# A change to a kernel

A Trainium2 kernel in raw Bass. Each change is traced through the code before it is run; then its result is given, and at the end why.

## The inputs

From the reference program:

~~~python
kernel_name = 'mk_xattn_ffn_d1_seqx_r4_355d5a'
~~~

The reference program's inputs, by name, type and shape:

~~~text
x: float32 [32, 128, 256]
ctx_1024: float32 [32, 128, 256]
L0_xattn_Wq: float32 [256, 256]
L0_xattn_bq: float32 [256]
L0_xattn_Wk: float32 [256, 256]
L0_xattn_bk: float32 [256]
L0_xattn_Wv: float32 [256, 256]
L0_xattn_bv: float32 [256]
L0_xattn_Wo: float32 [256, 256]
L0_xattn_bo: float32 [256]
L0_xattn_alpha: float32 [1, 16, 1, 1]
L0_ffn_Wr: float32 [256, 8]
L0_ffn_W1: float32 [8, 256, 1024]
L0_ffn_b1: float32 [8, 1024]
L0_ffn_W2: float32 [8, 1024, 256]
L0_ffn_b2: float32 [8, 256]
~~~

## The kernel

This version passes the check below. Parts that the changes do not touch are left out, as marked.

~~~python
from contextlib import ExitStack
import numpy as np
import concourse.bass as bass
from concourse import mybir
F32, BF16, F16, I32 = mybir.dt.float32, mybir.dt.bfloat16, mybir.dt.float16, mybir.dt.int32
ALU, ACT, AX = mybir.AluOpType, mybir.ActivationFunctionType, mybir.AxisListType
P = 128
NB, D, NH, DK = 32, 256, 16, 16
NP = NB // 2
T = NB * P
DC = D // P
NE, H = 8, 1024
# ... lines 13 to 15 left out
SLOT = TWO * P
NSLOT = 2 * T // SLOT + NE - 1
REGION = T + SLOT
REC = D + NE + 1
NSPLIT = 3
STRIP = 32
RROWS = NSPLIT * STRIP
VC = 32
X_SCALE = 2.0 ** 11
QK_SCALE = 2.0 ** 12
ONE = 1 << 23
# ... lines 27 to 33 stand in the diff
    "act_tanh": ["th0", "t20", "th1", "t21", "th2", "t22", "th3", "t23"],
    "dve_max": ["tw0", "tm0", "tw1", "tm1", "tw2", "tm2", "tw3", "tm3"],
    "pool_max": ["mh0", "ml0", "mh1", "ml1", "mh2", "ml2", "mh3", "ml3"],
    "pe_turn": ["ta0", "tt0", "ta1", "tt1", "ta2", "tt2", "ta3", "tt3"],
    "act_exp": ["ex00", "ex01", "ex10", "ex11", "ex20", "ex21", "ex30", "ex31"],
    "pe_values": ["pv0", "pv1", "pv2", "pv3"],
    "pe_first0": ["xct0", "qk0", "v0"],
    "pe_first1": ["xct1", "qk1", "v1"],
    "pe_stack0": ["stq0", "stk0"],
    "pe_stack1": ["stq1", "stk1"],
    "dve_second0": ["x10", "lm0ve"],
    "dve_second1": ["x11", "lm1ve"],
# ... lines 46 to 59 stand in the diff
    sems = {}
    def sig(event):
        name = PLACE[event][0] if event in PLACE else event
        if name not in sems:
            sems[name] = ctx.enter_context(nc.semaphore(name))
        return sems[name]
    def at(event, count):
        _, i, m = PLACE.get(event, ("", 0, 1))
        return sig(event), (count - 1) * m + i + 1
    def dma(event, count):
        return sig(event), 16 * count
# ... lines 71 to 75 left out
    xrec_d = nc.dram_tensor("xrec", [NE * REGION + SLOT, REC], I32).ap()
    w2s_d = nc.dram_tensor("w2s", [NE, P, 2 * HC * D], F16).ap()
    def alloc(stack, name, shape, dt):
        return stack.enter_context(nc.sbuf_tensor(name, shape, dt))
    def bank(name, shape, dt):
        return ctx.enter_context(nc.psum_tensor(name, shape, dt))
# ... lines 82 to 88 left out
    acc_cnt = alloc(ctx, "acc_cnt", [P, NE], BF16)
    ebase = alloc(ctx, "ebase", [P, 4, NE], F32)
    cnt_f = alloc(ctx, "cnt_f", [P, NE], F32)
    ones_b = alloc(ctx, "ones_b", [P, P], BF16)
# ... lines 93 to 114 left out
    def turn(what, p):
        return gen[place[what, p] % 3]
# ... lines 117 to 123 left out
    with ExitStack() as a:
# ... lines 125 to 127 left out
        wo_sb = alloc(a, "wo_sb", [P, DC, D], F32)
        wr_sb = alloc(a, "wr_sb", [P, DC, NE], F32)
        bqk = alloc(a, "bqk", [RROWS, 2 * D], F32)
        bqt = alloc(a, "bqt", [RROWS, 2 * D], BF16)
        bqp = alloc(a, "bqp", [RROWS, 2 * D], BF16)
# ... lines 133 to 138 stand in the diff
        arec = alloc(a, "arec", [P, 1], I32)
        escale = alloc(a, "escale", [P, 1], F32)
# ... lines 141 to 154 left out
        wdg = alloc(a, "wdg", [P, P], F32)
        wkk = alloc(a, "wkk", [P, 1], I32)
        wsc = alloc(a, "wsc", [P, 1], I32)
        wcl = alloc(a, "wcl", [P, 1], F32)
        pair = lambda name, shape, dt: [alloc(a, f"{name}{b}", shape, dt) for b in range(2)]
# ... lines 160 to 179 left out
        mhl = pair("mhl", [P, 2, 8], BF16)
        negb = alloc(a, "negb", [P, P], BF16)
        pt = pair("pt", [P, 2, 512], F32)
        osb = alloc(a, "osb", [P, 512], F32)
# ... lines 184 to 190 stand in the diff
        rec = pair("rec", [P, 4, REC], I32)
        r = {k: alloc(a, f"r_{k}", [P, 4, NE], F32)
             for k in ("l", "q", "eq", "v", "oh1", "oh2", "w1", "w2", "pos", "m1", "m2")}
        rs = {k: alloc(a, f"rs_{k}", [P, 4], F32)
              for k in ("l1", "l2", "d", "e", "vm", "sm", "v1", "v2", "pos1", "pos2")}
        hot = alloc(a, "hot", [P, 4, NE], BF16)
        acc2 = alloc(a, "acc2", [P, 4, NE], BF16)
        idx = alloc(a, "idx", [P, 2, 4], I32)
# ... lines 199 to 207 left out
        def sync_program(sp):
            for dst, src in ((wq_sb, wq), (wk_sb, wk), (wv_sb, wv), (wo_sb, wo), (wr_sb, wr)):
                sp.dma_start(dst[:, :, :], src.rearrange("(k q) n -> q k n", q=P)).then_inc(sig("set_w"), 16)
            sp.dma_start(b1r[:, :], b1.rearrange("e (m q) -> (e m) q", q=P)).then_inc(sig("set_w"), 16)
            def load(b, p):
                row = (2 * p + b) * P
                if p:
                    sp.wait_ge(*at(f"xn{b}", p))
                sp.dma_start(xin[b][:, :], x[row:row + P, :]).then_inc(sig(f"ldx{b}"), 16)
                if p >= 2:
                    sp.wait_ge(*at(f"v{b}", p - 1))
# ... lines 219 to 225 stand in the diff
                if p:
                    sp.wait_ge(*at("wlo", p))
                if p < NE:
                    src = w1[p:p + 1, :, :].rearrange("o (k q) h -> q (o k) h", q=P)
                else:
                    src = w2[p - NE:p - NE + 1, :, :].rearrange("o (k q) h -> q (o k) h", q=P)
                sp.dma_start(wl[:, :].rearrange("q (k h) -> q k h", k=DC if p < NE else HC), src).then_inc(sig("ldw"), 16)
            def store_x1(b, p):
                sp.wait_ge(*at(f"x1{b}", p + 1))
                row = (2 * p + b) * P
                sp.dma_start(out[row:row + P, :], x1[b][:, :]).then_inc(sig(f"stx{b}"), 16)
            def flat_rows(p):
                for b in range(2):
                    sp.wait_ge(*at(f"rowk{b}", p + 1))
                    if p:
                        sp.wait_ge(*at(f"su{2 * b + 1}", p))
                    for s in range(NSPLIT):
                        dst = uk[b][RROWS + s:RROWS + s + 1, :].rearrange("o (j k) -> o j k", k=P)
                        sp.dma_start(dst, kbr[b][s * STRIP:s * STRIP + NH, :]).then_inc(sig(f"flat{b}"), 16)
            def store_w2(p):
# ... lines 246 to 270 stand in the diff
                        sp.dma_start(xrec_d[row:row + P, :], padrec[:, :]).then_inc(sig("set_pad"), 16)
                    sp.wait_ge(*at("set_dve", 1))
                    sp.dma_start(out[T:T + P, :], zrow[:, :]).then_inc(sig("set_pad"), 16)
            sp.wait_ge(*at("cnt_i", 1))
            for e in range(0, NE, 2):
                row = sp.value_load(cnt_i[0:1, e:e + 1], min_val=0, max_val=T)
                sp.dma_start(xrec_d[bass.ds(row + e * REGION, SLOT), :].rearrange("(i q) w -> q i w", q=P),
                             padrec[:, :].unsqueeze(1).to_broadcast([P, TWO, REC])).then_inc(sig("pad_sp"), 16)
            sp.wait_ge(*dma("pad_sp", NE // 2))
            for b in range(2):
                sp.wait_ge(*dma(f"stx{b}", NP))
            sp.wait_ge(*dma("stw", NE))
            sp.wait_ge(*dma("set_pad", TWO + 1))
        def tensor_program(pe):
            pe.wait_ge(*at("set_pool", 2))
            pe.wait_ge(*dma("set_w", 6))
            pe.transpose(gen[0][:, 0:NE * HC], b1r[:, :], idf[0:NE * HC, 0:NE * HC]).then_inc(sig("set_bt"), 1)
            pe.wait_ge(*dma("set_v", 5))
# ... lines 289 to 295 left out
            for k in range(DC):
                ins = pe.matmul(gen[1][:, 0:D], bv_wide[:, k, :], wo_sb[:, k, :], start=(k == 0), stop=(k == DC - 1))
# ... lines 298 to 304 stand in the diff
                for k in range(DC):
                    ins = pe.transpose(g[:, k * P:(k + 1) * P], xn[b][:, k * P:(k + 1) * P], idf[:, :])
                ins.then_inc(sig(f"xct{b}"), 1)
            def project(b, p):
# ... lines 309 to 313 left out
                pe.wait_ge(*dma(f"ldc{b}_{p % 2}", p // 2 + 1))
# ... lines 315 to 321 left out
            def rows(p):
                pe.wait_ge(*at("parts", p + 1))
                gb = pe_turn(pe, "rows_t", p)[:, :].bitcast(BF16)
                for b in range(2):
                    for i in range(2):
                        o = (2 * b + i) * P
                        ins = pe.transpose(gb[0:RROWS, o:o + P], ar[:, b, i, :], idb[:, :])
                ins.then_inc(sig("rows_t"), 1)
            def stack(b, p):
# ... lines 331 to 343 left out
            def factors(n, p):
                b, h = divmod(n, 2)
                pe.wait_ge(*at(f"rowq{b}", p + 1))
                pe.wait_ge(*dma(f"flat{b}", NSPLIT * (p + 1)))
# ... lines 348 to 354 left out
            def scores(n, p):
# ... lines 356 to 366 left out
            def turned(n, i, p):
# ... lines 368 to 381 left out
            def values(n, p):
# ... lines 383 to 394 left out
            def heads_back(b, p):
                g = pe_turn(pe, f"ob{b}", p)
                pe.wait_ge(*at("osb", 2 * p + b + 1))
                for q in range(4):
                    ins = pe.transpose(g[:, q * P:(q + 1) * P], osb[:, q * P:(q + 1) * P], idf[:, :])
                ins.then_inc(sig("ob"), 1)
            def turn_on(b, p):
                g = pe_turn(pe, f"oc{b}", p)
                pe.wait_ge(*at("on", 2 * p + b + 1))
                for k in range(DC):
                    ins = pe.transpose(g[:, k * P:(k + 1) * P], on[:, k * P:(k + 1) * P], idf[:, :])
# ... lines 406 to 414 stand in the diff
                pe.wait_ge(*at(f"y{b}", p + 1))
                for k in range(DC):
                    ins = pe.transpose(g[:, k * P:(k + 1) * P], xn2[b][:, k * P:(k + 1) * P], idf[:, :])
                ins.then_inc(sig(f"xu{b}"), 1)
            def logits(b, p):
                g = pe_turn(pe, f"lg{b}", p)
                pe.wait_ge(*at("xue", 2 * p + b + 1))
                for k in range(DC):
                    ins = pe.matmul(g[:, 0:NE], xn2t[:, k, :], wr_sb[:, k, :], start=(k == 0), stop=(k == DC - 1))
                ins.then_inc(sig("lg"), 1)
            def ranks(p):
                g = pe_turn(pe, "rank", p)
                pe.wait_ge(*at("racc", p // 2 + 1))
                pe.matmul(g[:, 0:4 * NE], lstrict[:, :], hot[:, :, :].rearrange("p b e -> p (b e)"), start=True, stop=False)
                pe.matmul(g[:, 0:4 * NE], ones_b[:, :], acc2[:, :, :].rearrange("p b e -> p (b e)"),
                          start=False, stop=True).then_inc(sig("rank"), 1)
            def weight_products(p):
                pe.wait_ge(*dma("ldw", p + 1))
# ... lines 433 to 437 left out
                ins.then_inc(sig("wgr"), 1)
            def weight_sum(p):
                g = pe_turn(pe, "wsum", p)
                pe.wait_ge(*at("wss", p + 1))
# ... lines 442 to 517 stand in the diff
        def scalar_program(act):
            for dst, src, n in ((bqk[:, 0:D], bq, RROWS), (bqk[:, D:2 * D], bk, RROWS), (bv_sb[:, :], bv, P),
                                (bo_sb[:, :], bo, P), (al[:, :], alpha, P)):
                act.dma_start(dst, src.partition_broadcast(n)).then_inc(sig("set_v"), 16)
            act.wait_ge(*at("set_pool", 2))
            for b in range(2):
                for i in range(b == 0, NSPLIT):
                    act.dma_start(uk[b][i * STRIP:(i + 1) * STRIP, :], uk[0][0:STRIP, :]).then_inc(sig("set_uk"), 16)
            act.wait_ge(*at("set_a", 6))
            def x_turned(b, p):
                act.wait_ge(*at(f"xct{b}", p + 1))
                if p:
                    act.wait_ge(*at(f"qk{b}", p))
                act.activation(xct[b][:, :, :], turn(f"xct{b}", p)[:, 0:D].rearrange("p (a t) -> p a t", t=P),
                               ACT.Copy).then_inc(sig(f"xce{b}"), 1)
# ... lines 533 to 553 left out
            def stack(b, p):
                act.wait_ge(*at(f"stq{b}", p + 1))
                if p:
                    act.wait_ge(*at(f"su{2 * b + 1}", p))
                act.activation(qt[b][:, :, :], turn(f"qte{b}", p)[:, 0:2 * P].rearrange("p (j t) -> p j t", t=P),
                               ACT.Copy).then_inc(sig(f"qte{b}"), 1)
                act.wait_ge(*at(f"stk{b}", p + 1))
                act.activation(kt[b][:, :, :, :].rearrange("p k o t -> p (k o t)"), turn(f"kte{b}", p)[:, :],
                               ACT.Copy).then_inc(sig(f"kte{b}"), 1)
            def factors(n, p):
                h = n % 2
                act.wait_ge(*at(f"u{n}", p + 1))
                if n >= 2 or p:
                    act.wait_ge(*at(f"tw{n ^ 2}", p + 1 if n >= 2 else p))
                act.activation(th[h][:, :], u_ps[:, :], ACT.Tanh, scale=0.5).then_inc(sig(f"th{n}"), 1)
                act.wait_ge(*at(f"th{n}", p + 1))
                act.activation(th[h][:, :], th[h][:, :], ACT.Square).then_inc(sig(f"t2{n}"), 1)
            def turned(n, i, p):
                act.wait_ge(*at(f"tt{n}" if i else f"ta{n}", p + 1))
                if n >= 2 or p:
                    act.wait_ge(*at(f"pv{n ^ 2}", p + 1 if n >= 2 else p))
                act.activation(pt[n % 2][:, i, :], turn(f"ex{n}{i}", p)[:, :], ACT.Exp,
                               scale=escale[:, :]).then_inc(sig(f"ex{n}{i}"), 1)
            def heads_out(b, p):
                act.wait_ge(*at(f"pv{2 * b + 1}", p + 1))
                if 2 * p + b:
                    act.wait_ge(*at("ob", 2 * p + b))
                act.activation(osb[:, :], pv_ps[:, :], ACT.Copy).then_inc(sig("osb"), 1)
            def o_turned(b, p):
                act.wait_ge(*at("oc", 2 * p + b + 1))
                if 2 * p + b:
                    act.wait_ge(*at("wo", 2 * p + b))
                act.activation(ot[:, :, :], turn(f"oc{b}", p)[:, 0:D].rearrange("p (k t) -> p k t", t=P),
                               ACT.Copy).then_inc(sig("ote"), 1)
            def record_high(b, p):
                if p >= 4:
                    act.wait_ge(*dma("scat", 8 * (p // 2 - 1)))
                act.wait_ge(*at(f"y{b}", p + 1))
                act.activation(rec[p // 2 % 2][:, 2 * (p % 2) + b, :].bitcast(F16)[:, 0:D], xn2[b][:, :], ACT.Copy).then_inc(sig(f"rh{b}"), 1)
# ... lines 593 to 595 left out
                act.activation(xn2t[:, :, :], turn(f"xu{b}", p)[:, 0:D].rearrange("p (k t) -> p k t", t=P),
                               ACT.Copy).then_inc(sig("xue"), 1)
            def route_exp(p):
                act.wait_ge(*at("rd", p // 2 + 1))
                act.activation(rs["e"][:, :], rs["d"][:, :], ACT.Exp).then_inc(sig("re"), 1)
            def weight_high(p):
                act.wait_ge(*at("wsc", p + 1))
                if p > NE:
# ... lines 604 to 659 stand in the diff
                act.dma_start(xrec_d[bass.ds(row + e * REGION, SLOT), :].rearrange("(i q) w -> q i w", q=P),
                              padrec[:, :].unsqueeze(1).to_broadcast([P, TWO, REC])).then_inc(sig("pad_act"), 16)
            act.wait_ge(*dma("pad_act", NE // 2))
        def vector_program(dve):
            steps = 0
            def step(ins):
                nonlocal steps
                steps += 1
                ins.then_inc(sig("own"), 1)
                dve.wait_ge(sig("own"), steps)
# ... lines 670 to 689 left out
            dve.wait_ge(*dma("set_v", 5))
# ... lines 691 to 702 left out
            dve.memset(signs[:, NH:2 * NH], -1.0)
# ... lines 704 to 709 stand in the diff
                row = slice(i * STRIP, i * STRIP + 1)
                dve.tensor_copy(bqt[:, :], bqk[:, :]).then_inc(sig("set_p"), 1)
                dve.wait_ge(*at("set_p", 2 * i + 2))
                dve.tensor_copy(bqp[row, :], bqt[row, :])
                dve.tensor_tensor(bqk[:, :], bqk[:, :], bqt[:, :], ALU.subtract).then_inc(sig("set_p"), 1)
# ... lines 715 to 722 left out
            dve.tensor_reduce(b1ss[:, :], b1q[:, :, :], AX.X, ALU.add).then_inc(sig("set_b"), 1)
# ... lines 724 to 729 stand in the diff
            exponent(b1ss[:, :], kb[:, :])
# ... lines 731 to 742 left out
            def means(b, p):
                dve.wait_ge(*dma(f"ldx{b}", p + 1))
                if p:
                    dve.wait_ge(*at(f"xn{b}", p))
                statistics(xin[b][:, :], b, "ln")
# ... lines 748 to 761 left out
            def logarithms(p):
# ... lines 763 to 769 left out
                if p:
                    dve.wait_ge(*at("rows_t", p))
# ... lines 772 to 780 left out
            def unit_coefficients(p):
# ... lines 782 to 790 left out
            def rows(p):
                gb = turn("rows_t", p)[:, :].bitcast(BF16)
                dve.wait_ge(*at("rows_t", p + 1))
                for b in range(2):
                    if p:
                        dve.wait_ge(*at(f"su{2 * b + 1}", p))
                    dve.tensor_copy(aq[b][0:RROWS, :], gb[0:RROWS, 2 * b * P:(2 * b + 1) * P]).then_inc(sig(f"rowq{b}"), 1)
                    if p:
                        dve.wait_ge(*dma(f"flat{b}", NSPLIT * p))
                    dve.tensor_copy(kbr[b][:, :], gb[0:RROWS, (2 * b + 1) * P:(2 * b + 2) * P]).then_inc(sig(f"rowk{b}"), 1)
            def scores(n, p):
# ... lines 802 to 814 left out
            def heads_back(b, p):
# ... lines 816 to 822 left out
                for h in range(2):
                    ins = dve.tensor_tensor(
                        on[:, h * P:(h + 1) * P].rearrange("p (a j d) -> p a j d", a=4, d=DK),
                        g[:, :, 2 * h:2 * h + 2, 0:DK],
                        rz[:, :, 2 * h:2 * h + 2].unsqueeze(3).to_broadcast([P, 4, 2, DK]), ALU.mult)
# ... lines 828 to 844 stand in the diff
            f = lambda t: r[t][:, :, :]
# ... lines 846 to 852 left out
            def choose(p):
                dve.wait_ge(*at("rl_0", p + 1))
                dve.wait_ge(*at("rl_1", p + 1))
                best("l", 1)
# ... lines 857 to 862 stand in the diff
                step(dve.tensor_scalar(rs["sm"][:, :], rs["e"][:, :], 1.0, None, ALU.add))
                step(dve.reciprocal(rs["v1"][:, :], rs["sm"][:, :]))
                step(dve.tensor_tensor(rs["v2"][:, :], rs["e"][:, :], rs["v1"][:, :], ALU.mult))
                step(dve.tensor_tensor(f("w1"), f("oh1"), wide("v1"), ALU.mult))
                step(dve.tensor_tensor(f("w2"), f("oh2"), wide("v2"), ALU.mult))
                if m >= 2:
                    dve.wait_ge(*dma("scat", 8 * (m - 1)))
                dve.tensor_tensor(rec[m % 2][:, :, :].bitcast(F32)[:, :, D:D + NE], f("w1"), f("w2"), ALU.add)
                for t in range(4):
                    ins = dve.tensor_scalar(rec[m % 2][:, t, D + NE:D + NE + 1], tok[:, :], float(t * P), None, ALU.add)
# ... lines 873 to 885 stand in the diff
                dve.tensor_tensor(f("pos"), turn("rank", p)[:, 0:4 * NE].rearrange("p (b e) -> p b e", e=NE),
                                  ebase[:, :, :], ALU.add).then_inc(sig("rpos"), 1)
                dve.wait_ge(*at("rpos", m + 1))
                step(dve.tensor_tensor(f("m1"), f("oh1"), f("pos"), ALU.mult))
# ... lines 890 to 892 left out
                if m:
                    dve.wait_ge(*dma("scat", 8 * m))
                dve.tensor_copy(idx[:, 0, :], rs["pos1"][:, :])
                dve.tensor_copy(idx[:, 1, :], rs["pos2"][:, :]).then_inc(sig("ridx"), 1)
            def weight_diagonal(p):
                dve.wait_ge(*at("wgr", p + 1))
                dve.tensor_tensor(wdg[:, :], turn("wgr", p)[:, 0:P], idf[:, :], ALU.mult).then_inc(sig("wdg"), 1)
                dve.wait_ge(*at("wdg", p + 1))
                if p:
                    dve.wait_ge(*at("wsum", p))
                dve.tensor_reduce(wss[:, :], wdg[:, :], AX.X, ALU.add).then_inc(sig("wss"), 1)
            def weight_low(p):
                dve.wait_ge(*at("whi", p + 1))
                if p > NE:
                    dve.wait_ge(*dma("stw", p - NE))
                which = 1 if p < NE else 2
                dve.scalar_tensor_tensor(weight_tile(which, p % NE, 1), wl[:, :], wsc[:, :].bitcast(F32),
                                         weight_tile(which, p % NE, 0), ALU.mult, ALU.subtract).then_inc(sig("wlo"), 1)
            def weight_exponent(p):
                dst = k1 if p < NE else k2
                dve.wait_ge(*at("wsum", p + 1))
                dve.tensor_scalar(wcl[:, :], turn("wsum", p)[:, 0:1], 2.0 ** -60, None, ALU.max).then_inc(sig("wcl"), 1)
                dve.wait_ge(*at("wcl", p + 1))
# ... lines 916 to 963 stand in the diff
            dve.tensor_copy(cnt_i[:, :], cnt_f[:, :]).then_inc(sig("cnt_i"), 1)
# ... lines 965 to 985 left out
            dve.tensor_scalar(inv2[:, :], inv2[:, :], 155.0, float(ONE), ALU.subtract, ALU.mult).then_inc(sig("scales"), 1)
        def gpsimd_program(pool):
# ... lines 988 to 1007 left out
            pool.wait_ge(*at("set_dve", 1))
# ... lines 1009 to 1015 stand in the diff
                pool.tensor_tensor(rstd[:, :], var[:, :], mhalf[:, :], ALU.pow).then_inc(sig(f"ln{b}rs"), 1)
# ... lines 1017 to 1021 left out
            def norm_again(b, p):
# ... lines 1023 to 1032 left out
            def split_max(n, p):
                h = n % 2
                pool.wait_ge(*at(f"tm{n}", p + 1))
                if n >= 2 or p:
                    pool.wait_ge(*at(f"tt{n ^ 2}", p + 1 if n >= 2 else p))
# ... lines 1038 to 1048 stand in the diff
                pool.tensor_tensor(row[:, D:2 * D], xn2[b][:, :], row[:, 0:D], ALU.subtract).then_inc(sig(f"rl{b}"), 1)
            def units(p):
                pool.wait_ge(*at("coef", p + 1))
                for b in range(2):
# ... lines 1053 to 1057 left out
                    for odd in range(2):
                        of = lambda t: t.rearrange("p (k g) -> p k g", k=2)
                        ins = pool.tensor_tensor(
                            ku[b][:, :, odd, :, odd, :],
# ... lines 1062 to 1102 stand in the diff
            def _(eng): tensor_program(eng)
            @block.scalar
# ... lines 1105 to 1115 left out
    with ExitStack() as f:
# ... lines 1117 to 1130 left out
        def sync_slots(sp):
            def load(s):
                j = s % U
                if s >= U:
                    sp.wait_ge(*dma(f"add{j}", TWO * (s // U)))
                row = sp.value_load(slot_row[0:1, s:s + 1], min_val=0, max_val=NE * REGION)
                sp.dma_start(rb[j][:, :, :], xrec_d[bass.ds(row, SLOT), :].rearrange("(i q) w -> q i w", q=P)
                             ).then_inc(sig(f"ldrec{j}"), 16)
            sp.wait_ge(*at("tables", 1))
            for s in range(AHEAD):
                load(s)
            for i in range(NE):
                sp.dma_start(w2s[:, i, :, :, :].rearrange("q s k d -> q (s k d)"), w2s_d[i, :, :]).then_inc(sig(f"ldw2_{i}"), 16)
                if i == 0:
                    sp.dma_start(b2s[:, :, :], b2.partition_broadcast(P)).then_inc(sig("ldb2"), 16)
            for s in range(AHEAD, NSLOT):
                load(s)
        def tensor_slots(pe):
            def turn_records(s):
                g = turned_records(s).rearrange("p (a i t) -> p a i t", i=TWO, t=P)
                pe.wait_ge(*dma(f"ldrec{s % U}", s // U + 1))
# ... lines 1152 to 1312 left out
~~~

## The check

Each version is built for the chip and then run in the instruction-level simulator with its race detector on. The run must end, and the outputs must be finite and agree with the reference within bounds. A version can fail by a data race, a semaphore race, a deadlock, NaN or inf, wrong values, a read of memory that it has not written, or a refusal by the build. The simulator fills memory that was never written with NaN and refuses most reads of bytes that still belong to an earlier tile.

## Change 1, to the kernel above

~~~diff
--- before.py
+++ after.py
@@ -27,7 +27,7 @@
 LN2 = float(np.log(2.0))
 CHAINS = {
     "dve_norms": ["mant", "ah", "parts", "coef"],
-    "dve_route": ["rd", "rtok", "racc", "rpos", "ridx"],
+    "dve_route": ["rd", "racc", "rtok", "rpos", "ridx"],
     "dve_split": ["wdg", "wss", "wcl", "wsc"],
     "pe_factors": ["u0", "u1", "u2", "u3"],
     "pe_scores": ["su0", "su1", "su2", "su3"],
@@ -46,14 +46,14 @@
 }
 PLACE = {event: (chain, i, len(events)) for chain, events in CHAINS.items() for i, event in enumerate(events)}
 TURNS = [
-    ("ob1", -2, "on", 1), ("wo0", -2, "x10", None), ("ex00", -1, "ex00", None), ("oc1", -2, "ote", 1),
-    ("ex01", -1, "ex01", None), ("wo1", -2, "x11", None), ("qk0", 0, "qke0", None), ("v0", 0, "ve0", None),
-    ("ex10", -1, "ex10", None), ("xu0", -2, "xue", 0), ("ex11", -1, "ex11", None), ("lg0", -2, "rl_0", None),
-    ("rows_t", 0, "rowk1", None), ("ex20", -1, "ex20", None), ("ex21", -1, "ex21", None), ("xu1", -2, "xue", 1),
-    ("wgr", -1, "wdg", None), ("lg1", -2, "rl_1", None), ("qte0", 0, "qte0", None), ("kte0", 0, "kte0", None),
-    ("xct0", 1, "xce0", None), ("rank", -3, "rpos", None), ("wsum", -1, "wcl", None), ("ex30", -1, "ex30", None),
-    ("ex31", -1, "ex31", None), ("xct1", 1, "xce1", None), ("ob0", -1, "on", 0), ("qte1", 0, "qte1", None),
-    ("kte1", 0, "kte1", None), ("oc0", -1, "ote", 0), ("qk1", 1, "qke1", None), ("v1", 1, "ve1", None),
+    ("oc0", -2, "ote", 0), ("qte1", -1, "qte1", None), ("kte1", -1, "kte1", None), ("wo0", -2, "x10", None),
+    ("ob1", -2, "on", 1), ("qk1", 0, "qke1", None), ("v1", 0, "ve1", None), ("oc1", -2, "ote", 1),
+    ("ex00", -1, "ex00", None), ("wo1", -2, "x11", None), ("ex01", -1, "ex01", None), ("xu0", -2, "xue", 0),
+    ("qk0", 0, "qke0", None), ("v0", 0, "ve0", None), ("ex10", -1, "ex10", None), ("xct0", 1, "xce0", None),
+    ("lg0", -2, "rl_0", None), ("ex11", -1, "ex11", None), ("rows_t", 0, "rowk1", None), ("wgr", -1, "wdg", None),
+    ("xu1", -2, "xue", 1), ("ex20", -1, "ex20", None), ("ex21", -1, "ex21", None), ("xct1", 1, "xce1", None),
+    ("lg1", -2, "rl_1", None), ("rank", -3, "rpos", None), ("qte0", 0, "qte0", None), ("kte0", 0, "kte0", None),
+    ("ex30", -1, "ex30", None), ("ob0", -1, "on", 0), ("wsum", -1, "wcl", None), ("ex31", -1, "ex31", None),
 ]
 def build(nc, ctx, io):
     (x, c, wq, bq, wk, bk, wv, bv, wo, bo, alpha, wr, w1, b1, w2, b2, out) = io
@@ -133,6 +133,8 @@
         bv_sb = alloc(a, "bv_sb", [P, D], F32)
         bv_wide = alloc(a, "bv_wide", [P, DC, P], F32)
         bo_sb = alloc(a, "bo_sb", [P, D], F32)
+        bot = alloc(a, "bot", [RROWS, D], BF16)
+        bop = alloc(a, "bop", [RROWS, D], BF16)
         al = alloc(a, "al", [P, NH], F32)
         amax = alloc(a, "amax", [P, 1], F32)
         abig = alloc(a, "abig", [P, 1], I32)
@@ -184,7 +186,7 @@
         rz = alloc(a, "rz", [P, 4, 4], F32)
         on = alloc(a, "on", [P, D], F32)
         ot = alloc(a, "ot", [P, DC, P], F32)
-        xres, xb = pair("xres", [P, D], F32), pair("xb", [P, D], F32)
+        xres = pair("xres", [P, D], F32)
         x1 = pair("x1", [P, D], F32)
         xn2 = pair("xn2", [P, D], F32)
         xn2t = alloc(a, "xn2t", [P, DC, P], F32)
@@ -219,7 +221,7 @@
                 sp.dma_start(cin[b][:, p % 2, :, :].rearrange("q k t -> q (k t)"), c[row:row + P, :]).then_inc(sig(f"ldc{b}_{p % 2}"), 16)
             def residual(b, p):
                 if p:
-                    sp.wait_ge(*at(f"xb{b}", p))
+                    sp.wait_ge(*at(f"x1{b}", p))
                 row = (2 * p + b) * P
                 sp.dma_start(xres[b][:, :], x[row:row + P, :]).then_inc(sig(f"ldr{b}"), 16)
             def load_weights(p):
@@ -246,25 +248,26 @@
                 sp.wait_ge(*at("wlo", p + 1))
                 sp.dma_start(w2s_d[p - NE:p - NE + 1, :, :].rearrange("o q h -> q (o h)"),
                              wst[:, :, :].rearrange("q s h -> q (s h)")).then_inc(sig("stw"), 16)
-            for it in range(-2, NP + 2):
+            for it in range(-3, NP + 1):
+                if 0 <= it + 2 < NP:
+                    load(1, it + 2)
+                if 0 <= it < NP:
+                    load_weights(it)
+                if NE <= it - 1 < NP:
+                    store_w2(it - 1)
                 if 0 <= it < NP:
                     residual(1, it)
-                if 0 <= it - 2 < NP:
-                    store_x1(0, it - 2)
-                if 0 <= it + 2 < NP:
-                    load(0, it + 2)
-                    load(1, it + 2)
+                if 0 <= it + 3 < NP:
+                    load(0, it + 3)
                 if 0 <= it + 1 < NP:
                     residual(0, it + 1)
-                if 0 <= it < NP:
-                    load_weights(it)
+                if 0 <= it - 1 < NP:
+                    store_x1(0, it - 1)
                 if 0 <= it + 1 < NP:
                     flat_rows(it + 1)
                 if 0 <= it - 1 < NP:
                     store_x1(1, it - 1)
-                if NE <= it - 1 < NP:
-                    store_w2(it - 1)
-                if it == -2:
+                if it == -3:
                     sp.wait_ge(*at("set_pool", 4))
                     for i in range(TWO):
                         row = NE * REGION + i * P
@@ -298,7 +301,6 @@
             ins.then_inc(sig("set_bvo"), 1)
             pe.wait_ge(*dma("set_uk", 2 * NSPLIT - 1))
             pe.wait_ge(*at("set_b", 3))
-            pe.wait_ge(*at("set_bo", 1))
             def norm(b, p):
                 g = pe_turn(pe, f"xct{b}", p)
                 pe.wait_ge(*at(f"xn{b}", p + 1))
@@ -406,9 +408,12 @@
                 ins.then_inc(sig("oc"), 1)
             def project_out(b, p):
                 g = pe_turn(pe, f"wo{b}", p)
+                if p == 0 and b == 0:
+                    pe.wait_ge(*at("set_bo", 2 * NSPLIT + 1))
+                pe.matmul(g[:, 0:D], ones_b[0:RROWS, :], bop[:, :], start=True, stop=False)
                 pe.wait_ge(*at("ote", 2 * p + b + 1))
                 for k in range(DC):
-                    ins = pe.matmul(g[:, 0:D], ot[:, k, :], wo_sb[:, k, :], start=(k == 0), stop=(k == DC - 1))
+                    ins = pe.matmul(g[:, 0:D], ot[:, k, :], wo_sb[:, k, :], start=False, stop=(k == DC - 1))
                 ins.then_inc(sig("wo"), 1)
             def turn_y(b, p):
                 g = pe_turn(pe, f"xu{b}", p)
@@ -442,76 +447,75 @@
                 pe.matmul(g[:, 0:1], ones_f[:, :], wss[:, :], start=True, stop=True).then_inc(sig("wsum"), 1)
             for it in range(-1, NP + 3):
                 if 0 <= it - 2 < NP:
-                    heads_back(1, it - 2)
+                    turn_on(0, it - 2)
+                if 0 <= it - 1 < NP:
+                    factors(1, it - 1)
+                if 0 <= it - 2 < NP:
+                    values(2, it - 2)
+                if 0 <= it - 1 < NP:
+                    stack(1, it - 1)
+                if 0 <= it - 2 < NP:
+                    values(3, it - 2)
                 if 0 <= it - 1 < NP:
                     scores(1, it - 1)
                 if 0 <= it - 2 < NP:
                     project_out(0, it - 2)
-                if 0 <= it - 1 < NP:
-                    turned(0, 0, it - 1)
-                    factors(2, it - 1)
+                    heads_back(1, it - 2)
+                if 0 <= it < NP:
+                    project(1, it)
                 if 0 <= it - 2 < NP:
                     turn_on(1, it - 2)
                 if 0 <= it - 1 < NP:
+                    factors(2, it - 1)
+                    turned(0, 0, it - 1)
+                if 0 <= it - 2 < NP:
+                    project_out(1, it - 2)
+                if 0 <= it - 1 < NP:
                     turned(0, 1, it - 1)
-                    factors(3, it - 1)
                     scores(2, it - 1)
                 if 0 <= it - 2 < NP:
-                    project_out(1, it - 2)
+                    turn_y(0, it - 2)
                 if 0 <= it < NP:
                     project(0, it)
                 if 0 <= it - 1 < NP:
                     turned(1, 0, it - 1)
+                if 0 <= it + 1 < NP:
+                    norm(0, it + 1)
                 if 0 <= it - 2 < NP:
-                    turn_y(0, it - 2)
-                if 0 <= it - 1 < NP:
+                    logits(0, it - 2)
+                if 0 <= it - 1 < NP:
+                    factors(3, it - 1)
                     scores(3, it - 1)
                     turned(1, 1, it - 1)
                     values(0, it - 1)
-                if 0 <= it - 2 < NP:
-                    logits(0, it - 2)
                 if 0 <= it < NP:
                     rows(it)
-                if 0 <= it - 1 < NP:
-                    turned(2, 0, it - 1)
-                    turned(2, 1, it - 1)
-                if 0 <= it - 2 < NP:
-                    turn_y(1, it - 2)
                 if 0 <= it - 1 < NP:
                     weight_products(it - 1)
                     values(1, it - 1)
                 if 0 <= it - 2 < NP:
+                    turn_y(1, it - 2)
+                if 0 <= it - 1 < NP:
+                    turned(2, 0, it - 1)
+                    turned(2, 1, it - 1)
+                if 0 <= it + 1 < NP:
+                    norm(1, it + 1)
+                if 0 <= it < NP:
+                    factors(0, it)
+                if 0 <= it - 2 < NP:
                     logits(1, it - 2)
-                if 0 <= it < NP:
-                    stack(0, it)
-                if 0 <= it + 1 < NP:
-                    norm(0, it + 1)
                 if 0 <= it - 3 < NP and it % 2 == 0:
                     ranks(it - 3)
                 if 0 <= it < NP:
-                    factors(0, it)
-                if 0 <= it - 1 < NP:
+                    stack(0, it)
+                if 0 <= it - 1 < NP:
+                    turned(3, 0, it - 1)
+                    heads_back(0, it - 1)
                     weight_sum(it - 1)
                 if 0 <= it < NP:
                     scores(0, it)
                 if 0 <= it - 1 < NP:
-                    turned(3, 0, it - 1)
                     turned(3, 1, it - 1)
-                if 0 <= it + 1 < NP:
-                    norm(1, it + 1)
-                if 0 <= it - 1 < NP:
-                    values(2, it - 1)
-                if 0 <= it < NP:
-                    factors(1, it)
-                if 0 <= it - 1 < NP:
-                    heads_back(0, it - 1)
-                    values(3, it - 1)
-                if 0 <= it < NP:
-                    stack(1, it)
-                if 0 <= it - 1 < NP:
-                    turn_on(0, it - 1)
-                if 0 <= it + 1 < NP:
-                    project(1, it + 1)
             g = pe_turn(pe, "cnt", 0)
             pe.wait_ge(*at("racc", NP // 2))
             pe.matmul(g[:, 0:NE], ones_b[:, :], acc_cnt[:, :], start=True, stop=True).then_inc(sig("cnt_ps"), 1)
@@ -604,56 +608,58 @@
                     act.wait_ge(*dma("stw", p - NE))
                 act.activation(weight_tile(1 if p < NE else 2, p % NE, 0), wl[:, :], ACT.Identity,
                                scale=wsc[:, :].bitcast(F32)).then_inc(sig("whi"), 1)
-            for it in range(-1, NP + 2):
-                if 0 <= it - 2 < NP:
-                    record_high(1, it - 2)
-                if 0 <= it - 1 < NP:
-                    heads_out(0, it - 1)
-                if 0 <= it < NP:
-                    stack(0, it)
-                if 0 <= it + 1 < NP:
-                    x_turned(0, it + 1)
+            for it in range(-2, NP + 2):
+                if 0 <= it - 1 < NP:
+                    turned(3, 0, it - 1)
                 if 0 <= it < NP:
                     factors(0, it)
                 if 0 <= it - 1 < NP:
-                    turned(3, 0, it - 1)
+                    turned(3, 1, it - 1)
                     weight_high(it - 1)
-                    turned(3, 1, it - 1)
-                if 0 <= it + 1 < NP:
-                    x_turned(1, it + 1)
-                if 0 <= it - 2 < NP and it % 2:
-                    route_exp(it - 2)
+                    o_turned(0, it - 1)
+                    heads_out(1, it - 1)
                 if 0 <= it < NP:
                     stack(1, it)
-                if 0 <= it - 1 < NP:
-                    heads_out(1, it - 1)
-                    o_turned(0, it - 1)
-                if 0 <= it < NP:
                     factors(1, it)
                 if 0 <= it + 1 < NP:
                     squares(1, it + 1)
+                if 0 <= it - 1 < NP:
+                    o_turned(1, it - 1)
+                if 0 <= it + 1 < NP:
                     v_out(1, it + 1)
                 if 0 <= it < NP:
+                    factors(2, it)
                     turned(0, 0, it)
-                    factors(2, it)
-                if 0 <= it - 1 < NP:
-                    o_turned(1, it - 1)
-                if 0 <= it < NP:
-                    factors(3, it)
                     turned(0, 1, it)
+                if 0 <= it - 2 < NP and it % 2:
+                    route_exp(it - 2)
+                if 0 <= it - 1 < NP:
+                    record_high(0, it - 1)
                 if 0 <= it + 1 < NP:
                     squares(0, it + 1)
                     v_out(0, it + 1)
+                if 0 <= it < NP:
+                    turned(1, 0, it)
+                if 0 <= it + 1 < NP:
                     norm_ln(it + 1)
-                if 0 <= it - 1 < NP:
-                    record_high(0, it - 1)
+                if 0 <= it + 2 < NP:
+                    x_turned(0, it + 2)
                 if 0 <= it + 1 < NP:
                     norm_exp(it + 1)
                 if 0 <= it < NP:
-                    turned(1, 0, it)
                     turned(1, 1, it)
+                    factors(3, it)
+                if 0 <= it - 1 < NP:
+                    record_high(1, it - 1)
+                if 0 <= it < NP:
                     turned(2, 0, it)
                     turned(2, 1, it)
+                if 0 <= it + 2 < NP:
+                    x_turned(1, it + 2)
+                if 0 <= it < NP:
+                    heads_out(0, it)
+                if 0 <= it + 1 < NP:
+                    stack(0, it + 1)
             act.wait_ge(*at("cnt_i", 1))
             for e in range(1, NE, 2):
                 row = act.value_load(cnt_i[0:1, e:e + 1], min_val=0, max_val=T)
@@ -704,6 +710,7 @@
             dve.memset(colscale[:, NH:2 * NH], -0.5 * QK_SCALE)
             dve.tensor_scalar(colscale[:, 0:NH], al[:, :], arec[:, :].bitcast(F32), 0.5 * QK_SCALE,
                               ALU.mult, ALU.mult).then_inc(sig("set_a"), 1)
+            dve.memset(bop[:, :], 0.0)
             dve.memset(bqp[:, :], 0.0).then_inc(sig("set_p"), 1)
             dve.wait_ge(*at("set_p", 1))
             for i in range(NSPLIT):
@@ -724,6 +731,15 @@
             dve.wait_ge(*at("set_a", 6))
             dve.wait_ge(*at("set_bvo", 1))
             dve.tensor_tensor(bo_sb[:, :], gen[1][:, 0:D], bo_sb[:, :], ALU.add).then_inc(sig("set_bo"), 1)
+            for i in range(NSPLIT):
+                row = slice(i * STRIP, i * STRIP + 1)
+                dve.wait_ge(*at("set_bo", 2 * i + 1))
+                dve.tensor_copy(bot[:, :], bo_sb[0:RROWS, :]).then_inc(sig("set_bo"), 1)
+                dve.wait_ge(*at("set_bo", 2 * i + 2))
+                ins = dve.tensor_copy(bop[row, :], bot[row, :])
+                if i + 1 < NSPLIT:
+                    ins = dve.tensor_tensor(bo_sb[0:RROWS, :], bo_sb[0:RROWS, :], bot[:, :], ALU.subtract)
+                ins.then_inc(sig("set_bo"), 1)
             dve.wait_ge(*at("set_bs", 1))
             dve.tensor_scalar(b1ss[:, :], pv_ps[:, 0:NE], 2.0 ** -60, None, ALU.max).then_inc(sig("set_b"), 1)
             dve.wait_ge(*at("set_b", 3))
@@ -828,17 +844,17 @@
                 ins.then_inc(sig("on"), 1)
             def residual(b, p):
                 dve.wait_ge(*at("wo", 2 * p + b + 1))
-                dve.wait_ge(*at(f"xb{b}", p + 1))
+                dve.wait_ge(*dma(f"ldr{b}", p + 1))
                 if p:
                     dve.wait_ge(*dma(f"stx{b}", p))
                     dve.wait_ge(*at(f"y{b}", p))
-                dve.tensor_tensor(x1[b][:, :], turn(f"wo{b}", p)[:, 0:D], xb[b][:, :], ALU.add).then_inc(sig(f"x1{b}"), 1)
+                dve.tensor_tensor(x1[b][:, :], turn(f"wo{b}", p)[:, 0:D], xres[b][:, :], ALU.add).then_inc(sig(f"x1{b}"), 1)
                 dve.wait_ge(*at(f"x1{b}", p + 1))
                 statistics(x1[b][:, :], b, "lm")
             def logits(b, p):
                 dve.wait_ge(*at("lg", 2 * p + b + 1))
                 if p >= 2:
-                    dve.wait_ge(*at("racc", p // 2))
+                    dve.wait_ge(*at("rd", p // 2))
                 dve.tensor_scalar(r["l"][:, 2 * (p % 2) + b, :], turn(f"lg{b}", p)[:, 0:NE], 1.0 / X_SCALE, None,
                                   ALU.mult).then_inc(sig(f"rl_{b}"), 1)
             wide = lambda t: rs[t][:, :].unsqueeze(2).to_broadcast([P, 4, NE])
@@ -857,6 +873,15 @@
                 step(dve.scalar_tensor_tensor(f("q"), f("oh1"), -2.0 ** 100, f("l"), ALU.mult, ALU.add))
                 best("q", 2)
                 dve.tensor_tensor(rs["d"][:, :], rs["l2"][:, :], rs["l1"][:, :], ALU.subtract).then_inc(sig("rd"), 1)
+            def counts(p):
+                m = p // 2
+                if m:
+                    dve.wait_ge(*at("rank", m))
+                step(dve.tensor_tensor(hot[:, :, :], f("oh1"), f("oh2"), ALU.add))
+                step(dve.tensor_copy(acc2[:, 0, :], acc_cnt[:, :]))
+                for t in range(1, 4):
+                    step(dve.tensor_tensor(acc2[:, t, :], acc2[:, t - 1, :], hot[:, t - 1, :], ALU.add))
+                dve.tensor_tensor(acc_cnt[:, :], acc2[:, 3, :], hot[:, 3, :], ALU.add).then_inc(sig("racc"), 1)
             def shares(p):
                 m = p // 2
                 dve.wait_ge(*at("re", m + 1))
@@ -873,13 +898,6 @@
                 ins.then_inc(sig("rtok"), 1)
                 dve.wait_ge(*at("rtok", m + 1))
                 step(dve.tensor_scalar(tok[:, :], tok[:, :], float(4 * P), None, ALU.add))
-                if m:
-                    dve.wait_ge(*at("rank", m))
-                step(dve.tensor_tensor(hot[:, :, :], f("oh1"), f("oh2"), ALU.add))
-                step(dve.tensor_copy(acc2[:, 0, :], acc_cnt[:, :]))
-                for t in range(1, 4):
-                    step(dve.tensor_tensor(acc2[:, t, :], acc2[:, t - 1, :], hot[:, t - 1, :], ALU.add))
-                dve.tensor_tensor(acc_cnt[:, :], acc2[:, 3, :], hot[:, 3, :], ALU.add).then_inc(sig("racc"), 1)
             def positions(p):
                 m = p // 2
                 dve.wait_ge(*at("rank", m + 1))
@@ -916,48 +934,50 @@
                 exponent(wcl[:, :], wkk[:, :])
                 dve.tensor_copy(dst[:, p % NE:p % NE + 1], wkk[:, :])
                 dve.tensor_scalar(wsc[:, :], wkk[:, :], -float(ONE), 268.0 * ONE, ALU.mult, ALU.add).then_inc(sig("wsc"), 1)
-            for it in range(-2, NP + 3):
-                if 0 <= it < NP:
-                    logarithms(it)
-                    unit_coefficients(it)
-                if 0 <= it - 2 < NP:
-                    logits(0, it - 2)
-                if 0 <= it < NP:
-                    rows(it)
-                if 0 <= it - 1 < NP:
-                    scores(3, it - 1)
-                    weight_diagonal(it - 1)
-                if 0 <= it - 2 < NP:
-                    logits(1, it - 2)
-                if 0 <= it - 3 < NP and it % 2 == 0:
-                    positions(it - 3)
-                if 0 <= it - 2 < NP and it % 2:
-                    choose(it - 2)
-                if 0 <= it - 1 < NP:
+            for it in range(-3, NP + 2):
+                if 0 <= it - 1 < NP:
+                    heads_back(0, it - 1)
                     weight_exponent(it - 1)
-                if 0 <= it + 2 < NP:
-                    means(0, it + 2)
                 if 0 <= it < NP:
                     scores(0, it)
                 if 0 <= it - 1 < NP:
-                    heads_back(0, it - 1)
                     weight_low(it - 1)
+                    residual(0, it - 1)
+                    heads_back(1, it - 1)
+                if 0 <= it < NP:
+                    scores(1, it)
                 if 0 <= it + 2 < NP:
                     means(1, it + 2)
-                if 0 <= it - 2 < NP and it % 2:
-                    shares(it - 2)
-                if 0 <= it - 1 < NP:
-                    heads_back(1, it - 1)
-                    residual(0, it - 1)
-                if 0 <= it < NP:
-                    scores(1, it)
-                    scores(2, it)
-                if 0 <= it - 1 < NP:
-                    residual(1, it - 1)
                 if 0 <= it + 1 < NP:
                     squares(1, it + 1)
+                if 0 <= it - 1 < NP:
+                    residual(1, it - 1)
+                if 0 <= it < NP:
+                    scores(2, it)
+                if 0 <= it + 1 < NP:
                     squares(0, it + 1)
                     mantissas(it + 1)
+                if 0 <= it - 2 < NP and it % 2:
+                    counts(it - 2)
+                    shares(it - 2)
+                if 0 <= it + 1 < NP:
+                    logarithms(it + 1)
+                if 0 <= it - 1 < NP:
+                    logits(0, it - 1)
+                if 0 <= it + 1 < NP:
+                    unit_coefficients(it + 1)
+                    rows(it + 1)
+                if 0 <= it < NP:
+                    weight_diagonal(it)
+                    scores(3, it)
+                if 0 <= it - 1 < NP:
+                    logits(1, it - 1)
+                if 0 <= it - 2 < NP and it % 2:
+                    positions(it - 2)
+                if 0 <= it + 3 < NP:
+                    means(0, it + 3)
+                if 0 <= it - 1 < NP and it % 2 == 0:
+                    choose(it - 1)
             dve.wait_ge(*at("cnt_ps", 1))
             dve.tensor_copy(cnt_f[:, :], turn("cnt", 0)[:, 0:NE]).then_inc(sig("cnt"), 1)
             dve.wait_ge(*at("cnt", 1))
@@ -1009,7 +1029,6 @@
             pool.tensor_copy(padrec[:, D + NE:D + NE + 1], tok[:, :]).then_inc(sig("set_pool"), 1)
             pool.wait_ge(*at("set_pool", 3))
             pool.iota(tok[:, :], [[0, 1]], base=0, channel_multiplier=1).then_inc(sig("set_pool"), 1)
-            pool.wait_ge(*at("set_bo", 1))
             def norm(b, p):
                 _, mv, var, rstd = norm_bufs["ln"][b]
                 pool.wait_ge(*at(f"ln{b}ve", p + 1))
@@ -1038,11 +1057,6 @@
                 pool.tensor_copy(mhl[h][:, 0, :], tm[h][:, :]).then_inc(sig(f"mh{n}"), 1)
                 pool.wait_ge(*at(f"mh{n}", p + 1))
                 pool.tensor_tensor(mhl[h][:, 1, :], tm[h][:, :], mhl[h][:, 0, :], ALU.subtract).then_inc(sig(f"ml{n}"), 1)
-            def add_bias(b, p):
-                pool.wait_ge(*dma(f"ldr{b}", p + 1))
-                if p:
-                    pool.wait_ge(*at(f"x1{b}", p))
-                pool.tensor_tensor(xb[b][:, :], xres[b][:, :], bo_sb[:, :], ALU.add).then_inc(sig(f"xb{b}"), 1)
             def record_low(b, p):
                 pool.wait_ge(*at(f"rh{b}", p + 1))
                 row = rec[p // 2 % 2][:, 2 * (p % 2) + b, :].bitcast(F16)
@@ -1062,41 +1076,46 @@
                             qk[:, b, NH + odd:2 * NH:2, :].rearrange("p (k g) d -> p k g d", k=2),
                             of(na["coef"][:, b, NH + odd:2 * NH:2]).unsqueeze(3).to_broadcast([P, 2, 4, DK]), ALU.mult)
                 ins.then_inc(sig("unit"), 1)
-            def scatter(p):
+            def scatter(t, i, p):
                 m = p // 2
+                pool.wait_ge(*at("rtok", m + 1))
                 pool.wait_ge(*at("ridx", m + 1))
                 for b in range(2):
                     pool.wait_ge(*at(f"rl{b}", p + 1))
-                for t in range(4):
-                    for i in range(2):
-                        pool.indirect_dma_start(xrec_d[:, :], bass.IndirectOffsetOnAxis(ap=idx[:, i, t:t + 1], axis=0),
-                                                rec[m % 2][:, t, :], None).then_inc(sig("scat"), 16)
+                pool.indirect_dma_start(xrec_d[:, :], bass.IndirectOffsetOnAxis(ap=idx[:, i, t:t + 1], axis=0),
+                                        rec[m % 2][:, t, :], None).then_inc(sig("scat"), 16)
             for it in range(-2, NP + 3):
+                if 0 <= it - 1 < NP:
+                    split_max(1, it - 1)
+                if 0 <= it - 2 < NP:
+                    norm_again(1, it - 2)
+                if 0 <= it - 1 < NP:
+                    split_max(2, it - 1)
+                if 0 <= it < NP:
+                    units(it)
+                if 0 <= it - 2 < NP:
+                    record_low(1, it - 2)
+                if 0 <= it - 1 < NP:
+                    split_max(3, it - 1)
+                if 0 <= it - 3 < NP and it % 2 == 0:
+                    scatter(0, 0, it - 3)
+                    scatter(0, 1, it - 3)
+                    scatter(1, 0, it - 3)
+                    scatter(1, 1, it - 3)
+                    scatter(2, 0, it - 3)
+                    scatter(2, 1, it - 3)
+                    scatter(3, 0, it - 3)
+                    scatter(3, 1, it - 3)
+                if 0 <= it < NP:
+                    split_max(0, it)
+                if 0 <= it + 2 < NP:
+                    norm(0, it + 2)
                 if 0 <= it - 2 < NP:
                     record_low(0, it - 2)
-                    record_low(1, it - 2)
-                if 0 <= it - 1 < NP:
-                    split_max(3, it - 1)
-                if 0 <= it + 2 < NP:
-                    norm(0, it + 2)
-                if 0 <= it < NP:
-                    split_max(0, it)
-                if 0 <= it - 3 < NP and it % 2 == 0:
-                    scatter(it - 3)
                 if 0 <= it - 1 < NP:
                     norm_again(0, it - 1)
-                if 0 <= it < NP:
-                    add_bias(0, it)
-                    split_max(1, it)
                 if 0 <= it + 2 < NP:
                     norm(1, it + 2)
-                if 0 <= it < NP:
-                    split_max(2, it)
-                    add_bias(1, it)
-                if 0 <= it - 1 < NP:
-                    norm_again(1, it - 1)
-                if 0 <= it + 1 < NP:
-                    units(it + 1)
             pool.wait_ge(*dma("scat", 4 * NP))
         with nc.Block() as block:
             @block.tensor
~~~

### Trace

1. The diff in order.
 - `dve_route` swaps `rtok` and `racc`.
 - TURNS is reordered (32 entries, three `gen` banks).
 - `bot`/`bop` [96, 256] BF16 are added and the `xb` pair is removed.
 - SP `residual` waits `x1{b}` instead of `xb{b}`, and the SP loop is reordered over -3..16.
 - PE drops its `set_bo` wait. `project_out` gains a bias matmul from `ones_b`/`bop`, and its loop is reordered.
 - The ACT loop is reordered over -2..17.
 - DVE zeroes `bop`, splits `bo_sb` into three bf16 rows, and reads `xres` in `residual`. `logits` waits `rd`, `counts` is split out of `shares`, and the loop runs -3..17.
 - Pool loses `add_bias` and its `set_bo` wait. `scatter` becomes per (t, i), and its loop is reordered.

2. Chain order of `dve_route`. For p=1, `choose(1)` runs at DVE it=2. Then `counts(1)`, `shares(1)` and `positions(1)` run at it=3, and `choose(3)` at it=4. The increments come as rd, racc, rtok, rpos, ridx, which is the new list. The last is p=15: choose at it=16, the rest at it=17, inside `range(-3, NP + 2)`. The count stays one-to-one.

3. Bank order. PE at one trip issues oc0, qte1/kte1, wo0, ob1, qk1/v1, oc1, ex00, wo1, ex01, xu0, qk0/v0, ex10, xct0, lg0, ex11, rows_t, wgr, xu1, ex20, ex21, xct1, lg1, rank, qte0/kte0, ex30, ob0, wsum, ex31. TURNS lists exactly this sequence with shifts -2, -1, 0, +1, -3 as in the calls. How `place` is built is left out, but the orders agree.

4. Bias split. `set_bo` reaches 1 by the add. Trip i=0 raises it to 2 (bot) and 3 (subtract), i=1 to 4 and 5, i=2 to 6 and 7. PE waits `2 * NSPLIT + 1` = 7. The `bop` rows 0, 32 and 64 are written and all others are zeroed. The copy into `bop` at i=0 and i=1 carries no increment of its own, but a later instruction on the same engine does. In the bias matmul both operands are BF16 with 96 contraction rows, and the result has 256 fp32 columns in one bank. `start=True` there and `start=False` on the k matmuls form one group. By the Trainium skill's PSUM page the first matmul clears the bits and the rest accumulate, so the sum is the split `bo_sb` plus the product. The output covers 128 partitions both times. Legal, and the values are right.

5. `xres` ordering. DVE waits `dma(f"ldr{b}", p + 1)` before reading it. SP overwrites it only after `at(f"x1{b}", p)`, the increment of the add that read it. There is no data race. The new wait, however, is met much later than the old one, since `xb` came from Pool early and `x1` comes after the attention output. Where does SP stand while it waits?

6. SP, first trips.
 - At it=-1, `residual(0, 0)` has p=0 and no wait, then `flat_rows(0)` is issued once its row events arrive.
 - At it=0, `load_weights(0)` has no `wlo` wait (p=0), and `residual(1, 0)` has no wait either.
 - Then `load(0, 3)` waits `xn0` and, for p=3, `v0` count 2. The second is PE `project(0, 1)` at PE it=1, which stands before `factors(0, 1)` and can be reached.
 - Then comes `residual(0, it + 1)` = `residual(0, 1)`, whose line is `sp.wait_ge(*at(f"x1{b}", p))`, so `x10` count 1. In chain `dve_second0` that is value (1-1)*2+0+1 = 1.
 - Only after it, in program order, come `store_x1(0, -1)` (skipped) and `flat_rows(1)`.

7. Who raises `x10` to 1? DVE `residual(0, 0)` does, called as `residual(0, it - 1)` at DVE it=1. Its first line is `dve.wait_ge(*at("wo", 2 * p + b + 1))`, so `wo` >= 1. That comes from PE `project_out(0, 0)`, called as `project_out(0, it - 2)` at PE it=2.

8. What must PE finish before its it=2? At it=1 it calls `factors(0, it)` = `factors(0, 1)`. The printed lines are `b, h = divmod(n, 2)`, so b=0, and `pe.wait_ge(*dma(f"flat{b}", NSPLIT * (p + 1)))`, which is 3*2 = 6 DMAs or value 96. `flat_rows(0)` supplies three DMAs on `flat0`, value 48. The other three are issued by `flat_rows(1)`, called as `flat_rows(it + 1)` at SP it=0, behind the blocked wait of step 6.

9. Could something else break the loop? `flat0` is incremented only inside `flat_rows`, and SP executes its waits in program order, so `flat_rows(1)` cannot pass `residual(0, 1)`. PE matmuls and waits also follow program order; the Trainium skill's TensorE page allows only weight loads to be pulled ahead. `x10` has no other printed increment. DVE `scores(0, 1)`, placed before `residual(0, 0)` in DVE it=1, would add a second dependence on PE, but the loop does not need it. The cycle is closed: SP waits `x10` >= 1; DVE waits `wo` >= 1; PE waits `flat0` >= 96; SP has not issued those DMAs.

10. Did the removed wait have the same shape? Formerly `residual(0, 1)` at SP it=0 waited `xb0` >= 1. Pool raised it in `add_bias(0, 0)` at its it=0, and that needed only `ldr0` and the Pool work before it, not `wo`. The wait was therefore met before PE's trip 1 needed `flat`. Moving the release to `x1` while leaving `residual(0, it + 1)` before `flat_rows(it + 1)` is what adds the loop.

11. Remaining places, briefly.
 - `residual(1, 1)` at SP it=1 waits `x11` >= 1. It comes after `flat_rows(1)` in SP order and before `flat_rows(2)`. DVE `residual(1, 0)` at it=1 needs `wo` >= 2, from PE it=2 before `factors(0, 2)`, so that one is reachable.
 - `scatter` waits rtok, ridx and both `rl`; `record_low(1, 1)` at Pool it=3 precedes `scatter(.., 1)` at it=4, and eight DMAs keep the `scat` counts.
 - `logits(0, 2)` at DVE it=3 waits `rd` count 1, produced at it=2. After `rd`, `counts` and `shares` use `oh1`, `oh2` and `e`, not `l`, so the overwrite is harmless.
 - Dropping `xb` removes its only printed users.

12. Weighing. No data race or wrong value appeared in the places traced, and the bias arithmetic holds. The cycle of steps 6 to 9 involves only printed waits and fixed program orders, so it would occur on every schedule, at the second pair of tiles, before any output is complete. The forecast is a hang: SP at `x10` >= 1, PE at `flat0` >= 96, DVE starved of PE results.

Verdict before the run: it deadlocks (chance of passing: 4 in 100).

### Result

The version deadlocked.

~~~text
DeadlockException: Deadlock detected!
simulate(): machine quiescent with 14 timeline(s) still parked — deadlock:
  Core 0: PE waits for SP, SP waits for DVE, DVE waits for PE.
  Core 0: PE is stuck at I-349 (EventSemaphore, just before kernel.py:355): flat0 (Sem126) is 48 and must be >= 96. SP I-11878 (DMACopy, kernel.py:246) would add 16, but comes 2 instructions after I-11875, where SP is stuck; 44 more instructions would add to it.
  Core 0: SP is stuck at I-11875 (DMACopy, kernel.py:226): dve_second0 (Sem158) is 0 and must be >= 1. DVE I-7639 (TensorTensor, kernel.py:851) would 
~~~

## Trying a fix

Step 8 with the cycle of step 9 found this: PE holds 48 of 96 on `flat0`, SP is parked at `x10` (`dve_second0` 0 of 1) ahead of `flat_rows(1)`. The same slip sits at `store_x1(0, it - 1)`, whose `stx0` count DVE `residual(0, it)` needs, so both must precede `residual(0, it + 1)`.

~~~diff
--- before.py
+++ after.py
@@ -260,10 +260,9 @@
                 if 0 <= it + 3 < NP:
                     load(0, it + 3)
-                if 0 <= it + 1 < NP:
-                    residual(0, it + 1)
                 if 0 <= it - 1 < NP:
                     store_x1(0, it - 1)
                 if 0 <= it + 1 < NP:
                     flat_rows(it + 1)
+                    residual(0, it + 1)
                 if 0 <= it - 1 < NP:
                     store_x1(1, it - 1)
~~~

SP now stores x1 of pair `it - 1` and issues `flat_rows(it + 1)` before it waits for `x10` of pair `it`. The `x`, `c` and weight loads needed up to that point are already earlier in SP order, and the later `load(1, it + 3)` is used only after that x1. Counts and space do not change. The remaining risk is a fault in left-out lines, or in the other reordered loops, that the early hang hid. Chance of passing: 85 in 100.

The patched version passed the check.

The run confirms that the build and the simulator accept the new order, though the patched version was not run on a chip. The patch cures the fault: the wait for `x10` stays, and both things it depends on now go out first. The move of `residual(0, it + 1)` past `store_x1(0, it - 1)` was never run alone, so that half rests on the code. Given up is the earlier issue of that one `xres` load.

## Why change 1 failed

The deciding rule comes from the code and the message: each program meets its waits in order, so a DMA behind a blocked wait is never issued. Before the change Pool's `add_bias` released `xres`. For pair 0 it did not wait for `x1`, and for a later pair it waited only for `x1` of the pair before. The `flat_rows` DMAs and the x1 store that this earlier `x1` needs already stood ahead of the SP wait, so the wait closed no loop. The change makes the same SP wait ask for `x1` of one pair later, whose `flat_rows` DMAs and x1 store stand behind it.

A chip would hang too, since the unsatisfiable waits are in the program; the Trainium skill's page on debugging hangs lists these as a cause (not run).

The trace in hindsight. Steps 6 to 9 decided it and hold. Steps 7 and 9 name the `wo` wait, but DVE likely stops earlier, at `heads_back(0, 0)`, whose PE transposes also follow `factors(0, 1)`; the cycle is the same. The trace did not list the `stx0` wait in DVE `residual`, which ties `store_x1(0, it - 1)` to the same SP wait from it=1 on.

Step 3 rested on the left-out construction of `place`, and step 11 partly on left-out lines of the routing code. The patched version keeps the bias split, bank order and routing changes that steps 2 to 5 and 11 cleared, so their doubts are settled for the simulator only. It also leaves `residual(1, it)` ahead of `flat_rows(it + 1)`, so its pass bears out what step 11 says of `residual(1, 1)`.

To carry over. When a buffer's release moves to a later event, as here from `xb` to `x1`, list what the waiting queue issues after that wait, loads and stores alike, and check that none of it is needed to produce the new event.
